# Interleaving the next head pair's q/k projections with the current pair's scores, and splitting row statistics and stack-load semaphores to match

A Trainium2 kernel in raw Bass, reviewed for correctness before it was run.

## The reference

~~~python
import numpy as np
import jax
import jax.numpy as jnp
def _softmax(x, axis=-1):
    return jax.nn.softmax(x, axis=axis)
def _gelu(x):
    return jax.nn.gelu(x, approximate=True)
def _silu(x):
    return jax.nn.silu(x)
def _sigmoid(x):
    return jax.nn.sigmoid(x)
def _layernorm(x, axis=-1, eps=1e-05):
    m = jnp.mean(x, axis=axis, keepdims=True)
    v = jnp.var(x, axis=axis, keepdims=True)
    return (x - m) / jnp.sqrt(v + eps)
def _scatter_add(tgt, idx, src, axis=0):
    return tgt.at[idx].add(src)
def _segment_sum(src, seg, n):
    return jax.ops.segment_sum(src, seg, n)
kernel_name = 'mk_seq_postln_d1_jaxref_r8_964969'
def setup_inputs(seed: int=0):
    np.random.seed(seed)
    _w = jnp.asarray
    def _L0_attn_setup():
        import jax, jax.numpy as jnp
        import numpy as np
        B, T, C = (64, 32, 128)
        N_HEAD, HEAD_SIZE, KV_RANK = (16, 64, 128)
        BLOCK_SIZE = 32
        key = jax.random.key(seed)
        ks = jax.random.split(key, 5)
        HD = N_HEAD * HEAD_SIZE
        def init(k, shape):
            fan_in = shape[0]
            bound = 1.0 / np.sqrt(fan_in)
            return jax.random.uniform(k, shape, jnp.float32, -bound, bound)
        return {'x': jax.random.normal(ks[0], (B, T, C), jnp.float32), 'w_kv_down': init(ks[1], (C, KV_RANK)), 'w_kv_up': init(ks[2], (KV_RANK, 2 * HD)), 'w_q': init(ks[3], (C, HD)), 'w_out': init(ks[4], (HD, C))}
    _L0_attn_in = _L0_attn_setup()
    def _L0_ffn_setup():
        import jax, jax.numpy as jnp
        import numpy as np
        BLOCK = 16
        _GRID = jnp.array([0.0, 0.5, 1.0, 1.5, 2.0, 3.0, 4.0, 6.0], dtype=jnp.float32)
        _MID = jnp.array([0.25, 0.75, 1.25, 1.75, 2.5, 3.5, 5.0], dtype=jnp.float32)
        def fp4_quant_dequant(x):
            shape = x.shape
            xb = x.reshape(shape[:-1] + (shape[-1] // BLOCK, BLOCK))
            scale = jnp.max(jnp.abs(xb), axis=-1, keepdims=True) / 6.0
            scale = jnp.maximum(scale, jnp.float32(1e-12))
            xn = xb / scale
            idx = jnp.searchsorted(_MID, jnp.abs(xn))
            q = _GRID[idx] * jnp.sign(xn) * scale
            return q.reshape(shape)
        def fp4_linear(x, w):
            xq = fp4_quant_dequant(x)
            wq = fp4_quant_dequant(w)
            return jnp.einsum('bsk,nk->bsn', xq, wq)
        key = jax.random.key(seed)
        k1, k2, k3, k4 = jax.random.split(key, 4)
        H, I = (128, 352)
        x = jax.random.normal(k1, (4, 512, H), dtype=jnp.float32)
        w_gate = jax.random.normal(k2, (I, H), dtype=jnp.float32) * 0.02
        w_up = jax.random.normal(k3, (I, H), dtype=jnp.float32) * 0.02
        w_down = jax.random.normal(k4, (H, I), dtype=jnp.float32) * 0.02
        return {'x': x, 'w_gate': w_gate, 'w_up': w_up, 'w_down': w_down}
    _L0_ffn_in = _L0_ffn_setup()
    _d = {'L0_attn_x': _L0_attn_in['x'], 'L0_attn_w_kv_down': _L0_attn_in['w_kv_down'], 'L0_attn_w_kv_up': _L0_attn_in['w_kv_up'], 'L0_attn_w_q': _L0_attn_in['w_q'], 'L0_attn_w_out': _L0_attn_in['w_out'], 'L0_ffn_w_gate': _L0_ffn_in['w_gate'], 'L0_ffn_w_up': _L0_ffn_in['w_up'], 'L0_ffn_w_down': _L0_ffn_in['w_down']}
    _x0 = _d['L0_attn_x']
    _d['L0_attn_x'] = jax.random.normal(jax.random.fold_in(jax.random.key(seed), 1), (1, 2048, 128), dtype=_x0.dtype)
    del _x0
    return _d
def reference(L0_attn_x, L0_attn_w_kv_down, L0_attn_w_kv_up, L0_attn_w_q, L0_attn_w_out, L0_ffn_w_gate, L0_ffn_w_up, L0_ffn_w_down):
    def _L0_attn_ref(x, w_kv_down, w_kv_up, w_q, w_out):
        import jax, jax.numpy as jnp
        import numpy as np
        B, T, C = (64, 32, 128)
        N_HEAD, HEAD_SIZE, KV_RANK = (16, 64, 128)
        BLOCK_SIZE = 32
        Bx, Tx, Cx = x.shape
        HD = N_HEAD * HEAD_SIZE
        latent_kv = x @ w_kv_down
        kv = latent_kv @ w_kv_up
        k, v = (kv[..., :HD], kv[..., HD:])
        k = k.reshape(Bx, Tx, N_HEAD, HEAD_SIZE)
        v = v.reshape(Bx, Tx, N_HEAD, HEAD_SIZE)
        q = (x @ w_q).reshape(Bx, Tx, N_HEAD, HEAD_SIZE)
        scale = HEAD_SIZE ** (-0.5)
        att = jnp.einsum('bqhd,bkhd->bhqk', q, k) * scale
        causal = jnp.tril(jnp.ones((Tx, Tx), dtype=bool))
        att = jnp.where(causal, att, -jnp.inf)
        att = jax.nn.softmax(att, axis=-1)
        y = jnp.einsum('bhqk,bkhd->bqhd', att, v)
        y = y.reshape(Bx, Tx, HD)
        return y @ w_out
    def _L0_ffn_ref(x, w_gate, w_up, w_down):
        import jax, jax.numpy as jnp
        import numpy as np
        BLOCK = 16
        _GRID = jnp.array([0.0, 0.5, 1.0, 1.5, 2.0, 3.0, 4.0, 6.0], dtype=jnp.float32)
        _MID = jnp.array([0.25, 0.75, 1.25, 1.75, 2.5, 3.5, 5.0], dtype=jnp.float32)
        def fp4_quant_dequant(x):
            shape = x.shape
            xb = x.reshape(shape[:-1] + (shape[-1] // BLOCK, BLOCK))
            scale = jnp.max(jnp.abs(xb), axis=-1, keepdims=True) / 6.0
            scale = jnp.maximum(scale, jnp.float32(1e-12))
            xn = xb / scale
            idx = jnp.searchsorted(_MID, jnp.abs(xn))
            q = _GRID[idx] * jnp.sign(xn) * scale
            return q.reshape(shape)
        def fp4_linear(x, w):
            xq = fp4_quant_dequant(x)
            wq = fp4_quant_dequant(w)
            return jnp.einsum('bsk,nk->bsn', xq, wq)
        gate = fp4_linear(x, w_gate)
        y = fp4_linear(x, w_up)
        h = jax.nn.silu(gate) * y
        return fp4_linear(h, w_down)
    x = L0_attn_x
    x = _layernorm(x + _L0_attn_ref(x, L0_attn_w_kv_down, L0_attn_w_kv_up, L0_attn_w_q, L0_attn_w_out), axis=-1)
    x = _layernorm(x + _L0_ffn_ref(x, L0_ffn_w_gate, L0_ffn_w_up, L0_ffn_w_down), axis=-1)
    return x
_drawn_inputs = setup_inputs
def setup_inputs(seed=0):
    import zlib
    import numpy as np
    out = dict(_drawn_inputs(seed))
    spreads = {}
    factors = {'L0_attn_w_kv_down': 4.28,
     'L0_attn_w_kv_up': 4.173,
     'L0_attn_w_q': 8.0,
     'L0_attn_w_out': 4.515,
     'L0_ffn_w_gate': 5.556,
     'L0_ffn_w_up': 5.286,
     'L0_ffn_w_down': 5.302}
    for name, (base, spread) in spreads.items():
        noise = np.random.default_rng([zlib.crc32(name.encode()), seed]).standard_normal(out[name].shape)
        drawn = base * np.exp(spread * noise) if base else spread * noise
        out[name] = jnp.asarray(drawn.astype(out[name].dtype))
    for name, factor in factors.items():
        out[name] = (out[name] * factor).astype(out[name].dtype)
    return out
~~~

## The kernel before

This version passed the check below.

Parts that the change does not touch are left out, as marked.

~~~python
import concourse.bass as bass
from concourse import mybir
from contextlib import ExitStack
F32 = mybir.dt.float32
F32R = mybir.dt.float32r
BF16 = mybir.dt.bfloat16
U32 = mybir.dt.uint32
ALU = mybir.AluOpType
ACT = mybir.ActivationFunctionType
AX = mybir.AxisListType
P = 128
T = 2048
C = 128
NT = T // P
HEADS, HEAD = 16, 64
HD = HEADS * HEAD
PAIRS = HEADS // 2
SCALE = HEAD ** -0.5
GT = 2
NG = NT // GT
GQ = GT * P
CH = 1024
BANK = 512
FF = 352
BLK = 16
FFK = [(0, 128), (128, 128), (256, 96)]
EPS = 1e-5
MASKED = -3.0e38
FP4_MAX = 6.0
HALF_MAGIC = 1.5 * 2 ** 22
SPLITTER = 2.0 ** 22 + 1
BELOW_ONE = 1.0 - 2.0 ** -23
def chunks(i):
    width = (i + 1) * P
    return [(a, min(CH, width - a)) for a in range(0, width, CH)]
def row_slots(i):
    out = []
    for c, (a, n) in enumerate(chunks(i)):
        out += [((0, c), (1, c))] if n <= BANK else [((0, c),), ((1, c),)]
    return out
LAG = 4
TURN_AGE, OUT_AGE = 3, 3
FEED_S, FEED_T = 5, 3
ACT_LATE, DVE_LATE = 3, 0
GAP = 4
QSTEPS = 10
def feed_chains():
    wait = [("gap",)] * GAP
    steps = []
    for g in range(NG + 1):
        first, second = [], []
        if g < NG:
            first += [("norm", 0, g, s) for s in range(3)] + wait + [("norm", 0, g, 3), ("abs", 0, g)]
            first += [("quant", 0, g, s) for s in range(QSTEPS)] + wait + [("turn", 0, g), ("product", g)]
        if g > 0:
            second += [("abs", 1, g - 1)] + [("quant", 1, g - 1, s) for s in range(QSTEPS)] + wait
            second += [("turn", 1, g - 1), ("sum", g - 1)] + [("norm", 1, g - 1, s) for s in range(3)]
            second += wait + [("norm", 1, g - 1, 3)]
        for k in range(max(len(first), len(second))):
            steps += first[k:k + 1] + second[k:k + 1]
    return steps
def pair_plan(last):
    plan = []
    waiting = []
    owed = []
    feed = feed_chains() if last else []
    turned = [0]
    def take():
        _, item, _ = waiting.pop(0)
        if item[0] in ("up", "down"):
            pay()
        plan.append(item)
        if item[0] == "M" and item[2] == GT * item[1] + GT - 1:
            waiting.insert(0, [0, ("O", item[1]), None])
        if item[0] == "up":
            owed.append(("product", item[1]))
# ... lines 77 to 81 left out
    def turning():
        while any(w[2] is not None and w[2] <= turned[0] - 3 for w in waiting):
            take()
        turned[0] += 1
    def grow(n):
        for w in waiting:
            w[0] += n
        while waiting and waiting[0][0] >= (OUT_AGE if waiting[0][1][0] == "O" else TURN_AGE):
            take()
    def put(it):
        if it[0] in ("V", "S", "P"):
            pay()
# ... lines 94 to 97 left out
        if it[0] == "T":
            waiting.append([0, ("M",) + it[1:], turned[0] - 1])
        feed_some({"T": FEED_T, "S": FEED_S}.get(it[0], 0), False)
    def feed_some(n, draining):
        for _ in range(n):
# ... lines 103 to 105 left out
            if it[:2] == ("norm", 0) and it[3] == 0 and ("O", it[2]) not in plan:
                return
            if it[0] in ("product", "sum"):
                reader = ({"product": "up", "sum": "down"}[it[0]], it[1])
                while draining and reader not in plan:
                    take()
                if reader not in plan:
                    return
                if it in owed:
                    pay()
                feed.pop(0)
                continue
            feed.pop(0)
            if it[0] == "gap":
                continue
            for _ in range(1 + it[1] if it[0] == "turn" else 0):
                turning()
            plan.append(it)
            if it[0] == "turn":
                grow(1 + it[1])
                waiting.append([0, (("up", "down")[it[1]], it[2]), turned[0] - 1 - it[1]])
    put(("V", 0))
    put(("V", 1))
    turns, norm = [], None
    for g in range(NG):
        slots = []
        for i in range(GT * g, GT * (g + 1)):
            for k, parts in enumerate(row_slots(i)):
                slots.append(("S", i, parts))
                if k == 0 and norm is not None:
                    slots.append(("N", norm))
            norm = i
        n = sum(s[0] == "S" for s in slots)
        lag = min(LAG, n - 1)
        k = done = 0
        for s in slots:
            put(s)
            k += s[0] == "S"
            want = len(turns) * max(0, k - lag) // (n - lag)
            while done < want:
                put(turns[done])
                done += 1
        turns = [("T", g, j) for j in range(GT * g + GT)]
    tail = [] if last else [("P", "q", 0), ("P", "q", 1), ("P", "k", 0), ("P", "k", 1)]
    for t in tail[:1] + [("N", NT - 1)] + tail[1:]:
        put(t)
    for t in turns:
        put(t)
    if last:
        while ("O", NG - 1) not in plan:
            take()
    while feed:
        feed_some(1, True)
    while waiting:
        take()
    pay()
    return plan
def later(plan, kind, turns):
    out, held, passed = [], None, 0
    for it in plan:
        if held and (it[0] in ("S", "V", "P", "N", "up", "down", "product", "sum") or passed == turns):
            out.append(held)
            held = None
        if it[0] == kind and turns:
            held, passed = it, 0
            continue
        if it[0] == "T":
            passed += 1
        out.append(it)
    return out + ([held] if held else [])
def numbers(plan):
    slot, turn, chunk, scaled = {}, {}, {}, {}
    ns = nt = nc_ = nn = 0
    for it in plan:
        if it[0] in ("V", "S", "P"):
            slot[it] = ns
            ns += 1
        if it[0] == "S":
            chunk[it] = nc_
            nc_ += 1
        if it[0] == "T":
            turn[it[1:]] = nt
            nt += 1
        if it[0] == "N":
            for c in range(len(chunks(it[1]))):
                for h in range(2):
                    nn += 1
# ... lines 193 to 205 left out
def block_kernel(nc, x, w_kv_down, w_kv_up, w_q, w_out, w_gate, w_up, w_down, out):
    pair = pair_plan(False)
    final = pair_plan(True)
    SLOT, TURN, CHUNK, SCALED = numbers(pair)
    FSLOT, FTURN, FCHUNK, FSCALED = numbers(final)
    HEAD_SLOTS = 10
    CHUNKS = sum(len(row_slots(i)) for i in range(NT))
    SLOTS = 2 + CHUNKS + 4
    TURNS = sum(GT * g + GT for g in range(NG))
    assert SLOTS % 2 == 0 and TURNS % 3 == 0
    NORMS = sum(2 * len(chunks(i)) for i in range(NT))
    TWO = [i for i in range(NT) if len(chunks(i)) == 2]
    LAST = PAIRS - 1
    x_t = x.rearrange("a (n p) c -> p (a n) c", p=P)
    out_t = out.rearrange("a (n p) c -> p (a n) c", p=P)
    with ExitStack() as ctx:
        def sb(name, shape, dt=F32):
            return ctx.enter_context(nc.sbuf_tensor(name, shape, dt))
        def psum(name, shape, dt=F32):
            return ctx.enter_context(nc.psum_tensor(name, shape, dt))
        def sem(name):
            return ctx.enter_context(nc.semaphore(name))
# ... lines 228 to 264 left out
        WIDE = (GT * C, 6 * C)
# ... lines 266 to 271 left out
        mv = [sb(f"mv{w}", [P, NG, GT, 2]) for w in range(2)]
        veps = [sb(f"veps{w}", [P, NG, GT]) for w in range(2)]
        rstd = [sb(f"rstd{w}", [P, NG, GT]) for w in range(2)]
        neg_half = sb("neg_half", [P, GT])
        z2 = [sb(f"z2{k}", [P, GT, C]) for k in range(2)]
        res = [sb(f"res{k}", [P, GT, C]) for k in range(2)]
        slots = [psum(f"slot{b}", [P, 2, BANK]) for b in range(2)]
        tp = [psum(f"tp{b}", [P, 2, GQ]) for b in range(3)]
        yo_ps = psum("yo_ps", [P, 2, GQ])
# ... lines 281 to 285 left out
        wo_loaded = sem("wo_loaded")
        ffw_loaded = sem("ffw_loaded")
        consts_made = sem("consts_made")
        consts_cast = sem("consts_cast")
        rows_cleared = sem("rows_cleared")
        slot_filled = sem("slot_filled")
        slot_free = [sem(f"slot_free{b}") for b in range(2)]
        max_ready = sem("max_ready")
        high_ready = sem("high_ready")
        stacks_loaded = sem("stacks_loaded")
        stat_step = sem("stat_step")
        shift_ready = sem("shift_ready")
        factor_ready = sem("factor_ready")
        scales_ready = sem("scales_ready")
        rows_begun = sem("rows_begun")
        rows_scaled = sem("rows_scaled")
        turn_filled = sem("turn_filled")
        turn_copied = [sem(f"turn_copied{k}") for k in range(3)]
        y_filled = sem("y_filled")
        y_copied = sem("y_copied")
        o_filled = sem("o_filled")
# ... lines 307 to 334 left out
        def _(sp):
            for k in range(2):
                sp.dma_start(resid[:, k * 8:(k + 1) * 8, :], x_t[:, k * 8:(k + 1) * 8, :]).then_inc(x_loaded, 16)
            sp.dma_start(w_d[:, :], w_kv_down).then_inc(wd_loaded, 16)
            def load_qk(p):
                sp.dma_start(w_qp[:, :], w_q[:, bass.ds(p * P, P)]).then_inc(wqk_loaded, 16)
                sp.dma_start(w_kp[:, :], w_kv_up[:, bass.ds(p * P, P)]).then_inc(wqk_loaded, 16)
            def load_v(p):
                sp.dma_start(w_vp[:, :], w_kv_up[:, bass.ds(p * P + HD, P)]).then_inc(wv_loaded, 16)
            def load_o(p):
                sp.dma_start(w_op[:, :], w_out[bass.ds(p * P, P), :]).then_inc(wo_loaded, 16)
            def move_halves(w, s, b, uses):
                sp.wait_ge(slot_free[b], uses)
                cols = slice(s * CH, (s + 1) * CH)
                up, down = slice(0, HEAD), slice(HEAD, P)
                if w == "q":
                    moves = [(q_st[0], down, q_lo, up), (q_st[1], up, q_lo, down)]
                else:
                    moves = [(k_st[0], down, k_sw[0], up), (k_sw[0], down, k_st[0], up),
                             (k_st[1], up, k_sw[1], down), (k_sw[1], up, k_st[1], down)]
                for to, a, frm, b in moves:
                    sp.dma_start(to[a, cols].bitcast(F32), frm[b, cols].bitcast(F32)).then_inc(stacks_loaded, 16)
            load_qk(0)
            load_v(0)
            load_o(0)
            for w in "qk":
                for s in range(2):
                    move_halves(w, s, s, {"q": 3, "k": 4}[w])
            def body(p):
                sp.wait_ge(slot_filled, slot_at(p, 0))
                load_qk(p + 1)
                sp.wait_ge(slot_filled, slot_at(p, 2))
                load_v(p + 1)
                for it in pair:
                    if it[0] == "P":
                        move_halves(it[1], it[2], SLOT[it] % 2, free_at(p, SLOT[it]) + 1)
                sp.wait_ge(o_filled, p * NG + NG)
                load_o(p + 1)
            with sp.Fori(0, LAST) as p:
                body(p)
            for g in range(NG):
                sp.wait_ge(res_ready, g + 1)
                sp.dma_start(out_t[:, g * GT:(g + 1) * GT, :], res[g % 2][:, :, :]).then_inc(stored[g % 2], 16)
            for k in range(2):
                sp.wait_ge(stored[k], 16 * (NG // 2))
        @block.gpsimd
        def _(pool):
# ... lines 382 to 389 left out
            def scale_rows(p, i):
                pool.wait_ge(scales_ready, p * NT + i + 1)
                pool.sem_inc(rows_begun, 1)
                buf = probs[(i // GT) % 2]
# ... lines 394 to 424 left out
        def _(act):
            def xT_copy(s):
                act.wait_ge(slot_filled, s + 1)
                act.copy(xT[:, s * CH:(s + 1) * CH], slots[s % 2][:, :, :]).then_inc(slot_free[s % 2], 1)
            def latent_copy(s):
                act.wait_ge(slot_filled, 2 + s + 1)
                act.copy(latT[:, s * CH:(s + 1) * CH], slots[s % 2][:, :, :]).then_inc(slot_free[s % 2], 1)
            def high_parts(p, w, s, filled, b):
                act.wait_ge(slot_filled, filled + 1)
                stack = q_st if w == "q" else k_st
# ... lines 435 to 440 left out
            def values(p, s):
                act.wait_ge(slot_filled, slot_at(p, s) + 1)
                act.copy(v[:, s * 8:(s + 1) * 8, :], slots[s % 2][:, :, :]).then_inc(slot_free[s % 2], 1)
            def exp_chunk(p, it, n, k):
                _, i, parts = it
                act.wait_ge(max_ready, p * CHUNKS + k + 1)
                for b, (h, c) in enumerate(parts):
                    a, width = chunks(i)[c]
                    scores = slots[n % 2][:, b:, :].rearrange("p a b -> p (a b)")[:, 0:width]
                    ins = act.activation(probs[(i // GT) % 2][:, i % GT, h, a:a + width], scores, ACT.Exp,
                                         bias=negmax[:, i, h, c:c + 1], scale=1.0,
                                         accum_out=rowsum[:, i, h, c:c + 1])
                ins.then_inc(slot_free[n % 2], 1)
            def factors(p, i):
                act.wait_ge(shift_ready, p * len(TWO) + TWO.index(i) + 1)
                act.activation(factor[:, i, :, :], shift[:, i, :, :], ACT.Exp).then_inc(factor_ready, 1)
            def turn_copy(p, g, j, n):
                act.wait_ge(turn_filled, p * TURNS + n + 1)
                lo = 0 if j <= GT * g else P
                act.copy(turned[n % 3][:, :, lo:GQ], tp[n % 3][:, :, lo:GQ]).then_inc(turn_copied[n % 3], 1)
            def y_copy(p, g):
                act.wait_ge(y_filled, p * NG + g + 1)
                act.copy(yT[g % 2][:, :], y_ps).then_inc(y_copied, 1)
            def body(p, plan, slot, turn, chunk):
                for it in plan:
                    if it[0] == "V":
                        values(p, it[1])
                    elif it[0] == "S":
                        exp_chunk(p, it, slot[it], chunk[it])
                    elif it[0] == "N" and it[1] in TWO:
                        factors(p, it[1])
                    elif it[0] == "T" and turn[it[1:]] % 3 != 2:
                        turn_copy(p, it[1], it[2], turn[it[1:]])
                    elif it[0] == "M" and it[2] == GT * it[1] + GT - 1:
                        y_copy(p, it[1])
                    elif it[0] == "P":
                        high_parts(p + 1, it[1], it[2], slot_at(p, slot[it]), slot[it] % 2)
                    elif it[0] == "abs":
                        w, g = it[1:]
                        if w == 0:
                            act.wait_ge(input_normed, g + 1)
                            magnitudes(0, g, flat(zn[g % 3]), GT * C)
                        else:
                            for t in range(GT):
                                m = slot[("up", g, t)]
                                act.wait_ge(slot_free[m % 2], free_at(p, m) + 1)
                            magnitudes(1, 2 + g, flat(hid[g % 2]), GT * FF)
                    elif it[0] == "turn":
                        feed_turned(p, it, turn)
                    elif it[0] == "up":
                        feed_gate(p, it[1], slot)
            def magnitudes(w, q, src, n):
                if q > 0:
                    act.wait_ge(quantised[w], q)
                act.activation(mag[w][:, 0:n], src, ACT.Abs).then_inc(mag_ready[w], 1)
            def feed_turned(p, it, turn):
                for t in range(1 + it[1]):
# ... lines 498 to 501 left out
                    else:
                        to, bank = flat(turned[n % 3]), flat(tp[n % 3])
                        act.copy(to[:, 0:256], bank[:, 0:256])
                        act.copy(to[0:96, 256:384], bank[0:96, 256:384]).then_inc(turn_copied[n % 3], 1)
            def feed_gate(p, g, slot):
                for t in range(GT):
                    m = slot[("up", g, t)]
                    act.wait_ge(slot_filled, slot_at(p, m) + 1)
                    act.activation(gate_s[g % 2][:, t, :], slots[m % 2][:, 0, 0:FF],
                                   ACT.Silu).then_inc(silu_ready, 1)
            act.dma_start(wgu_n[:, 0:2, :], w_gate[0:256, :].rearrange("(n p) c -> p n c", p=P)).then_inc(ffw_loaded, 16)
            act.dma_start(wgu_n[0:96, 2, :], w_gate[256:FF, :]).then_inc(ffw_loaded, 16)
            act.dma_start(wgu_n[:, 3:5, :], w_up[0:256, :].rearrange("(n p) c -> p n c", p=P)).then_inc(ffw_loaded, 16)
            act.dma_start(wgu_n[0:96, 5, :], w_up[256:FF, :]).then_inc(ffw_loaded, 16)
            act.dma_start(wd_n[:, :], w_down).then_inc(ffw_loaded, 16)
            act.wait_ge(ffw_loaded, 16 * 5)
            act.wait_ge(rows_cleared, 2)
            magnitudes(1, 0, flat(wgu_n), 6 * C)
            act.sem_inc(turn_copied[0], 1)
            act.sem_inc(turn_copied[1], 1)
            act.sem_inc(y_copied, 1)
            xT_copy(0)
            xT_copy(1)
            magnitudes(1, 1, wd_n[:, :], FF)
            latent_copy(0)
            latent_copy(1)
            for w in "qk":
                for s in range(2):
                    high_parts(0, w, s, 4 + {"q": 0, "k": 2}[w] + s, s)
            act.wait_ge(slot_filled, 9)
            act.copy(wgu_T[:, :, :], slots[0][:, :, 0:FF]).then_inc(slot_free[0], 1)
            act.wait_ge(slot_filled, 10)
            act.copy(flat(wd_T)[:, 0:256], slots[1][:, 0, 0:256])
            act.copy(wd_T[0:96, 2, :], slots[1][0:96, 0, 256:384]).then_inc(slot_free[1], 1)
            with act.Fori(0, LAST) as p:
                body(p, later(pair, "S", ACT_LATE), SLOT, TURN, CHUNK)
            body(LAST, later(final, "S", ACT_LATE), FSLOT, FTURN, FCHUNK)
        @block.vector
        def _(dve):
            dve.memset(wgu_n[96:P, 2, :], 0.0).then_inc(rows_cleared, 1)
            dve.memset(wgu_n[96:P, 5, :], 0.0).then_inc(rows_cleared, 1)
            dve.wait_ge(consts_made, 5)
            dve.tensor_copy(ident_b[:, :], ident[:, :]).then_inc(consts_cast, 1)
            dve.tensor_copy(mask_b[:, :], mask[:, :]).then_inc(consts_cast, 1)
            dve.sem_inc(turn_copied[2], 1)
            dve.sem_inc(o_added, 1)
            def low_parts(p, w, s, b):
                n = {"q": 0, "k": 2}[w] + s
                cols = slice(s * CH, (s + 1) * CH)
                scale = SCALE if w == "q" else 1.0
                stack = q_st if w == "q" else k_st
                dve.wait_ge(high_ready, p * 8 + 2 * n + 2)
                ps = slots[b][:, :, :].rearrange("p a b -> p (a b)")
                for h in range(2):
                    rows = slice(h * HEAD, (h + 1) * HEAD)
                    to = q_lo if w == "q" else k_sw[h]
                    ins = dve.scalar_tensor_tensor(out=to[rows, cols], in0=ps[rows, :], scalar=scale,
                                                   in1=stack[h][rows, cols].bitcast(F32),
                                                   op0=ALU.mult, op1=ALU.subtract)
                ins.then_inc(slot_free[b], 1)
            def chunk_max(p, it, n):
                _, i, parts = it
                h, c = parts[0]
                width = chunks(i)[c][1]
                dve.wait_ge(slot_filled, slot_at(p, n) + 1)
                if len(parts) == 2:
                    to, frm = negmax[:, i, :, c], slots[n % 2][:, :, 0:width]
                else:
                    to = negmax[:, i, h, c:c + 1]
                    frm = slots[n % 2][:, :, :].rearrange("p a b -> p (a b)")[:, 0:width]
                dve.tensor_reduce(to, frm, AX.X, ALU.max, negate=True).then_inc(max_ready, 1)
            def shifts(p, i, k):
                base = p * (4 * len(TWO)) + 4 * TWO.index(i)
                dve.wait_ge(max_ready, p * CHUNKS + k + 1)
                dve.tensor_reduce(lowest[:, i, :], negmax[:, i, :, :], AX.X, ALU.min).then_inc(stat_step, 1)
                dve.wait_ge(stat_step, base + 1)
                dve.tensor_tensor(shift[:, i, :, :], lowest[:, i, :].unsqueeze(2).to_broadcast([P, 2, 2]),
                                  negmax[:, i, :, :], ALU.subtract).then_inc(shift_ready, 1)
            def row_scales(p, i, n):
                base = p * (4 * len(TWO))
                if i not in TWO:
                    dve.wait_ge(slot_free[n % 2], free_at(p, n) + 1)
                    dve.reciprocal(scales[:, i, :, 0], rowsum[:, i, :, 0]).then_inc(scales_ready, 1)
                    return
                base = base + 4 * TWO.index(i)
                dve.wait_ge(factor_ready, p * len(TWO) + TWO.index(i) + 1)
                dve.tensor_tensor(part[:, i, :, :], factor[:, i, :, :], rowsum[:, i, :, :],
                                  ALU.mult).then_inc(stat_step, 1)
                dve.wait_ge(stat_step, base + 2)
                dve.tensor_reduce(total[:, i, :], part[:, i, :, :], AX.X, ALU.add).then_inc(stat_step, 1)
                dve.wait_ge(stat_step, base + 3)
                dve.reciprocal(inverse[:, i, :], total[:, i, :]).then_inc(stat_step, 1)
                dve.wait_ge(stat_step, base + 4)
                dve.tensor_tensor(scales[:, i, :, :], factor[:, i, :, :],
                                  inverse[:, i, :].unsqueeze(2).to_broadcast([P, 2, 2]),
                                  ALU.mult).then_inc(scales_ready, 1)
            def turn_copy(p, g, j, n):
                dve.wait_ge(turn_filled, p * TURNS + n + 1)
                lo = 0 if j <= GT * g else P
                dve.tensor_copy(turned[n % 3][:, :, lo:GQ], tp[n % 3][:, :, lo:GQ]).then_inc(turn_copied[n % 3], 1)
            def add_output(p, g):
                dve.wait_ge(o_filled, p * NG + g + 1)
                dst = resid[:, g * GT:(g + 1) * GT, :].rearrange("p a b -> p (a b)")
                dve.tensor_tensor(dst, o_ps, dst, ALU.add).then_inc(o_added, 1)
            def quantise(w, q, src, n, s):
                nb = n // BLK
                def blocks(t):
                    return t[:, 0:n].rearrange("p (b k) -> p b k", k=BLK)
                a, b, c = (t[w][:, 0:n] for t in (mag, qb, qc))
                top, scale = amax[w][:, 0:nb], qscale[w][:, 0:nb]
                if s == 0:
                    dve.wait_ge(mag_ready[w], q + 1)
                    dve.tensor_reduce(top, blocks(mag[w]), AX.X, ALU.max).then_inc(quant_step[w], 1)
                    return
                dve.wait_ge(quant_step[w], (QSTEPS - 1) * q + s)
                if s == 1:
# ... lines 618 to 642 left out
            def layer_norm(w, g, s):
                src = resid[:, g * GT:(g + 1) * GT, :] if w == 0 else z2[g % 2]
                dst = zn[g % 3] if w == 0 else res[g % 2]
                if s == 0:
                    if w == 0:
                        dve.wait_ge(o_added, os_added(LAST, g + 1))
                    else:
                        m = FSLOT[("down", g)]
                        dve.wait_ge(slot_free[m % 2], free_at(LAST, m) + 1)
                    for t in range(GT):
                        dve.bn_stats(stats[w][:, g, t, :], src[:, t, :]).then_inc(norm_step[w], 1)
# ... lines 654 to 657 left out
                elif s == 2:
                    dve.wait_ge(norm_step[w], 4 * g + 4)
                    dve.tensor_scalar(veps[w][:, g, :], mv[w][:, g, :, 1], EPS, None,
                                      ALU.add).then_inc(var_ready[w], 1)
                else:
                    dve.wait_ge(rstd_ready[w], g + 1)
                    if w == 1 and g >= 2:
                        dve.wait_ge(stored[g % 2], 16 * (g // 2))
                    for t in range(GT):
# ... lines 667 to 669 left out
            def product(p, g, slot):
                for t in range(GT):
                    m = slot[("up", g, t)]
                    dve.wait_ge(silu_ready, GT * g + t + 1)
                    ins = dve.tensor_tensor(hid[g % 2][:, t, :], slots[m % 2][:, 1, 0:FF], gate_s[g % 2][:, t, :],
                                            ALU.mult)
                    ins.then_inc(slot_free[m % 2], 1)
            def output_sum(p, g, slot):
                m = slot[("down", g)]
                dve.wait_ge(slot_filled, slot_at(p, m) + 1)
                dve.tensor_tensor(z2[g % 2][:, :, :], slots[m % 2][:, :, 0:C], zn[g % 3][:, :, :],
                                  ALU.add).then_inc(slot_free[m % 2], 1)
            def body(p, plan, slot, turn, chunk):
                for it in plan:
                    if it[0] == "S":
                        chunk_max(p, it, slot[it])
                    elif it[0] == "N":
                        i = it[1]
                        s = ("S", i, row_slots(i)[-1])
                        if i in TWO:
                            shifts(p, i, chunk[s])
                        row_scales(p, i, slot[s])
                    elif it[0] == "T" and turn[it[1:]] % 3 == 2:
                        turn_copy(p, it[1], it[2], turn[it[1:]])
                    elif it[0] == "O":
                        add_output(p, it[1])
                    elif it[0] == "P":
                        low_parts(p + 1, it[1], it[2], slot[it] % 2)
                    elif it[0] == "norm":
                        layer_norm(*it[1:])
                    elif it[0] == "quant":
                        w, g, s = it[1:]
                        quantise(w, (0, 2)[w] + g, flat((zn[g % 3], hid[g % 2])[w]), (GT * C, GT * FF)[w], s)
                    elif it[0] == "product":
                        product(p, it[1], slot)
                    elif it[0] == "sum":
                        output_sum(p, it[1], slot)
            for s in range(QSTEPS):
                quantise(1, 0, flat(wgu_n), 6 * C, s)
            for s in range(QSTEPS):
                quantise(1, 1, wd_n[:, :], FF, s)
            for w in "qk":
                for s in range(2):
                    low_parts(0, w, s, s)
            with dve.Fori(0, LAST) as p:
                body(p, later(pair, "S", DVE_LATE), SLOT, TURN, CHUNK)
            body(LAST, later(final, "S", DVE_LATE), FSLOT, FTURN, FCHUNK)
        @block.tensor
        def _(pe):
            def slot_reusable(p, n):
                pe.wait_ge(slot_free[n % 2], free_at(p, n))
            def project(w, s, b, lhs, rhs):
                for k in range(2):
                    a = s * CH + k * BANK
                    ins = pe.matmul(slots[b][:, k, :], lhs[:, :], rhs[:, a:a + BANK], start=True, stop=True)
                ins.then_inc(slot_filled, 1)
            def values(p, s, n):
                slot_reusable(p, n)
                pe.wait_ge(wv_loaded, (p + 1) * 16)
                for t in range(8):
                    j = s * 8 + t
                    ins = pe.matmul(slots[n % 2][:, t // 4, (t % 4) * P:(t % 4 + 1) * P],
                                    latT[:, j * P:(j + 1) * P], w_vp[:, :], start=True, stop=True)
                ins.then_inc(slot_filled, 1)
            def scores(p, it, n):
# ... lines 735 to 778 left out
            def turn_weights():
                pe.wait_ge(quantised[1], 1)
                pe.wait_ge(slot_free[0], 4)
                for w in range(2):
                    for k, (a, m) in enumerate(FFK):
                        ins = pe.transpose(slots[0][:, w, a:a + m], wgu_n[0:m, 3 * w + k, :], ident[0:m, 0:m])
                ins.then_inc(slot_filled, 1)
                pe.wait_ge(quantised[1], 2)
                pe.wait_ge(slot_free[1], 4)
                for k, (a, m) in enumerate(FFK):
                    ins = pe.transpose(slots[1][0:m, 0, k * P:(k + 1) * P], wd_n[:, a:a + m], ident[:, :])
                ins.then_inc(slot_filled, 1)
            def feed_turn(p, w, g, turns):
                pe.wait_ge(quantised[w], (0, 2)[w] + g + 1)
                for t in range(1 + w):
# ... lines 794 to 802 left out
                    ins.then_inc(turn_filled, 1)
            def feed_up(p, g, slot, turns):
                n = turns[("turn", 0, g, 0)]
                pe.wait_ge(turn_copied[n % 3], turns_copied(p, n))
                for t in range(GT):
                    m = slot[("up", g, t)]
                    slot_reusable(p, m)
                    for k in range(2):
                        ins = pe.matmul(slots[m % 2][:, k, 0:FF], turned[n % 3][:, 0, t * P:(t + 1) * P],
                                        wgu_T[:, k, :], start=True, stop=True)
                    ins.then_inc(slot_filled, 1)
            def feed_down(p, g, slot, turns):
                m = slot[("down", g)]
                slot_reusable(p, m)
                for t in range(GT):
                    n = turns[("turn", 1, g, t)]
                    pe.wait_ge(turn_copied[n % 3], turns_copied(p, n))
                    for k, (a, w) in enumerate(FFK):
                        ins = pe.matmul(slots[m % 2][:, t, 0:C], flat(turned[n % 3])[0:w, k * P:(k + 1) * P],
                                        wd_T[0:w, k, :], start=(k == 0), stop=(k == 2))
                ins.then_inc(slot_filled, 1)
            def body(p, plan, slot, turns, scaled):
                for it in plan:
                    if it[0] == "V":
                        values(p, it[1], slot[it])
                    elif it[0] == "S":
                        if it[1] == 0:
                            pe.wait_ge(stacks_loaded, (p + 1) * (16 * 12))
                        scores(p, it, slot[it])
                    elif it[0] == "T":
                        g, j = it[1:]
                        turn(p, g, j, turns[(g, j)], scaled)
                    elif it[0] == "M":
                        g, j = it[1:]
                        if j == 0:
                            pe.wait_ge(o_added, os_added(p, g))
                            if g == 0:
                                pe.wait_ge(slot_free[1], free_at(p, 1) + 1)
                        times_values(p, g, j, turns[(g, j)])
                    elif it[0] == "O":
                        project_out(p, it[1])
                    elif it[0] == "P":
                        slot_reusable(p, slot[it])
                        if it[1:] == ("q", 0):
                            pe.wait_ge(wqk_loaded, (p + 2) * 32)
                        w, rhs = (w_qp, xT) if it[1] == "q" else (w_kp, latT)
                        project(it[1], it[2], slot[it] % 2, w, rhs)
                    elif it[0] == "turn":
                        feed_turn(p, it[1], it[2], turns)
                    elif it[0] == "up":
                        feed_up(p, it[1], slot, turns)
                    elif it[0] == "down":
                        feed_down(p, it[1], slot, turns)
            pe.wait_ge(consts_made, 5)
            for s in range(2):
                pe.wait_ge(x_loaded, 32)
                for t in range(8):
                    ins = pe.transpose(slots[s][:, t // 4, (t % 4) * P:(t % 4 + 1) * P], resid[:, s * 8 + t, :],
                                       ident[:, :])
                ins.then_inc(slot_filled, 1)
            pe.wait_ge(wd_loaded, 16)
            for s in range(2):
                pe.wait_ge(slot_free[s], 1)
                project("l", s, s, w_d, xT)
            pe.wait_ge(wqk_loaded, 32)
            for s in range(2):
                pe.wait_ge(slot_free[s], 2)
                project("q", s, s, w_qp, xT)
            for s in range(2):
                pe.wait_ge(slot_free[s], 3)
                project("k", s, s, w_kp, latT)
            turn_weights()
            pe.wait_ge(consts_cast, 2)
            with pe.Fori(0, LAST) as p:
                body(p, pair, SLOT, TURN, SCALED)
            body(LAST, final, FSLOT, FTURN, FSCALED)
_INS = ["L0_attn_x", "L0_attn_w_kv_down", "L0_attn_w_kv_up", "L0_attn_w_q", "L0_attn_w_out",
        "L0_ffn_w_gate", "L0_ffn_w_up", "L0_ffn_w_down"]
_OUTS = [((1, 2048, 128), "float32")]
def kernel(**inputs):
# ... lines 883 to 888 left out
    for name in _INS:
        a = _np.ascontiguousarray(inputs[name])
        arrays[f"in_{name}_dram"] = a
        args.append(nc.dram_tensor(f"in_{name}_dram", a.shape, _mybir.dt.from_np(a.dtype), kind="ExternalInput").ap())
    for i, (shape, dtype) in enumerate(_OUTS):
        dt = _mybir.dt.from_np(_np.dtype(dtype))
        args.append(nc.dram_tensor(f"out_{i}_dram", shape, dt, kind="ExternalOutput").ap())
# ... lines 896 to 900 left out
~~~

## The change

The change hides the next head pair's q and k projections behind the attention work of the current pair instead of running all four at the end. Projections go in the order q0, k0, q1, k1. The first is issued during row group 5, when columns 0..1023 of q are no longer needed, and the others are spread through the tail, with four turns held back to fill it. `stacks_loaded` becomes one semaphore per column half, so early rows wait only for their own half. A new plan item `F` brings the shift and factor work of two-chunk rows forward, right behind their last score chunk.

~~~diff
--- before.py
+++ after.py
@@ -41,8 +41,10 @@
 LAG = 4
 TURN_AGE, OUT_AGE = 3, 3
 FEED_S, FEED_T = 5, 3
 ACT_LATE, DVE_LATE = 3, 0
+FIRST_P, KEEP, P_AFTER = 5, 4, 4
+PROJECTIONS = [("q", 0), ("k", 0), ("q", 1), ("k", 1)]
 GAP = 4
 QSTEPS = 10
 def feed_chains():
     wait = [("gap",)] * GAP
@@ -126,13 +128,16 @@
                 waiting.append([0, (("up", "down")[it[1]], it[2]), turned[0] - 1 - it[1]])
     put(("V", 0))
     put(("V", 1))
     turns, norm = [], None
+    parts_of = [] if last else [("P",) + w for w in PROJECTIONS]
     for g in range(NG):
         slots = []
         for i in range(GT * g, GT * (g + 1)):
             for k, parts in enumerate(row_slots(i)):
                 slots.append(("S", i, parts))
+                if k == len(row_slots(i)) - 1 and len(chunks(i)) == 2:
+                    slots.append(("F", i))
                 if k == 0 and norm is not None:
                     slots.append(("N", norm))
             norm = i
         n = sum(s[0] == "S" for s in slots)
@@ -140,18 +145,24 @@
         k = done = 0
         for s in slots:
             put(s)
             k += s[0] == "S"
-            want = len(turns) * max(0, k - lag) // (n - lag)
+            if parts_of and g == FIRST_P and k == n - 2:
+                put(parts_of.pop(0))
+            most = len(turns) - (KEEP if g == NG - 1 else 0)
+            want = most * max(0, k - lag) // (n - lag)
             while done < want:
                 put(turns[done])
                 done += 1
+        left = turns[done:]
         turns = [("T", g, j) for j in range(GT * g + GT)]
-    tail = [] if last else [("P", "q", 0), ("P", "q", 1), ("P", "k", 0), ("P", "k", 1)]
-    for t in tail[:1] + [("N", NT - 1)] + tail[1:]:
+    for t in parts_of[:1] + [("N", NT - 1)] + left + parts_of[1:2]:
         put(t)
-    for t in turns:
+    del parts_of[:2]
+    for k, t in enumerate(turns):
         put(t)
+        if parts_of and k >= P_AFTER:
+            put(parts_of.pop(0))
     if last:
         while ("O", NG - 1) not in plan:
             take()
     while feed:
@@ -160,20 +171,23 @@
         take()
     pay()
     return plan
 def later(plan, kind, turns):
-    out, held, passed = [], None, 0
+    out, held, passed = [], [], 0
     for it in plan:
+        if held and it[0] == "F":
+            held.append(it)
+            continue
         if held and (it[0] in ("S", "V", "P", "N", "up", "down", "product", "sum") or passed == turns):
-            out.append(held)
-            held = None
+            out += held
+            held = []
         if it[0] == kind and turns:
-            held, passed = it, 0
+            held, passed = [it], 0
             continue
         if it[0] == "T":
             passed += 1
         out.append(it)
-    return out + ([held] if held else [])
+    return out + held
 def numbers(plan):
     slot, turn, chunk, scaled = {}, {}, {}, {}
     ns = nt = nc_ = nn = 0
     for it in plan:
@@ -291,10 +305,11 @@
         slot_filled = sem("slot_filled")
         slot_free = [sem(f"slot_free{b}") for b in range(2)]
         max_ready = sem("max_ready")
         high_ready = sem("high_ready")
-        stacks_loaded = sem("stacks_loaded")
+        stacks_loaded = [sem(f"stacks_loaded{s}") for s in range(2)]
         stat_step = sem("stat_step")
+        lowest_ready = sem("lowest_ready")
         shift_ready = sem("shift_ready")
         factor_ready = sem("factor_ready")
         scales_ready = sem("scales_ready")
         rows_begun = sem("rows_begun")
@@ -352,15 +367,14 @@
                 else:
                     moves = [(k_st[0], down, k_sw[0], up), (k_sw[0], down, k_st[0], up),
                              (k_st[1], up, k_sw[1], down), (k_sw[1], up, k_st[1], down)]
                 for to, a, frm, b in moves:
-                    sp.dma_start(to[a, cols].bitcast(F32), frm[b, cols].bitcast(F32)).then_inc(stacks_loaded, 16)
+                    sp.dma_start(to[a, cols].bitcast(F32), frm[b, cols].bitcast(F32)).then_inc(stacks_loaded[s], 16)
             load_qk(0)
             load_v(0)
             load_o(0)
-            for w in "qk":
-                for s in range(2):
-                    move_halves(w, s, s, {"q": 3, "k": 4}[w])
+            for n, (w, s) in enumerate(PROJECTIONS):
+                move_halves(w, s, n % 2, 3 + n // 2)
             def body(p):
                 sp.wait_ge(slot_filled, slot_at(p, 0))
                 load_qk(p + 1)
                 sp.wait_ge(slot_filled, slot_at(p, 2))
@@ -466,9 +480,9 @@
                     if it[0] == "V":
                         values(p, it[1])
                     elif it[0] == "S":
                         exp_chunk(p, it, slot[it], chunk[it])
-                    elif it[0] == "N" and it[1] in TWO:
+                    elif it[0] == "F":
                         factors(p, it[1])
                     elif it[0] == "T" and turn[it[1:]] % 3 != 2:
                         turn_copy(p, it[1], it[2], turn[it[1:]])
                     elif it[0] == "M" and it[2] == GT * it[1] + GT - 1:
@@ -521,14 +535,14 @@
             act.sem_inc(turn_copied[1], 1)
             act.sem_inc(y_copied, 1)
             xT_copy(0)
             xT_copy(1)
-            magnitudes(1, 1, wd_n[:, :], FF)
             latent_copy(0)
             latent_copy(1)
-            for w in "qk":
-                for s in range(2):
-                    high_parts(0, w, s, 4 + {"q": 0, "k": 2}[w] + s, s)
+            for n, (w, s) in enumerate(PROJECTIONS):
+                high_parts(0, w, s, 4 + n, n % 2)
+                if n == 1:
+                    magnitudes(1, 1, wd_n[:, :], FF)
             act.wait_ge(slot_filled, 9)
             act.copy(wgu_T[:, :, :], slots[0][:, :, 0:FF]).then_inc(slot_free[0], 1)
             act.wait_ge(slot_filled, 10)
             act.copy(flat(wd_T)[:, 0:256], slots[1][:, 0, 0:256])
@@ -545,9 +559,9 @@
             dve.tensor_copy(mask_b[:, :], mask[:, :]).then_inc(consts_cast, 1)
             dve.sem_inc(turn_copied[2], 1)
             dve.sem_inc(o_added, 1)
             def low_parts(p, w, s, b):
-                n = {"q": 0, "k": 2}[w] + s
+                n = PROJECTIONS.index((w, s))
                 cols = slice(s * CH, (s + 1) * CH)
                 scale = SCALE if w == "q" else 1.0
                 stack = q_st if w == "q" else k_st
                 dve.wait_ge(high_ready, p * 8 + 2 * n + 2)
@@ -570,29 +584,27 @@
                     to = negmax[:, i, h, c:c + 1]
                     frm = slots[n % 2][:, :, :].rearrange("p a b -> p (a b)")[:, 0:width]
                 dve.tensor_reduce(to, frm, AX.X, ALU.max, negate=True).then_inc(max_ready, 1)
             def shifts(p, i, k):
-                base = p * (4 * len(TWO)) + 4 * TWO.index(i)
                 dve.wait_ge(max_ready, p * CHUNKS + k + 1)
-                dve.tensor_reduce(lowest[:, i, :], negmax[:, i, :, :], AX.X, ALU.min).then_inc(stat_step, 1)
-                dve.wait_ge(stat_step, base + 1)
+                dve.tensor_reduce(lowest[:, i, :], negmax[:, i, :, :], AX.X, ALU.min).then_inc(lowest_ready, 1)
+                dve.wait_ge(lowest_ready, p * len(TWO) + TWO.index(i) + 1)
                 dve.tensor_tensor(shift[:, i, :, :], lowest[:, i, :].unsqueeze(2).to_broadcast([P, 2, 2]),
                                   negmax[:, i, :, :], ALU.subtract).then_inc(shift_ready, 1)
             def row_scales(p, i, n):
-                base = p * (4 * len(TWO))
                 if i not in TWO:
                     dve.wait_ge(slot_free[n % 2], free_at(p, n) + 1)
                     dve.reciprocal(scales[:, i, :, 0], rowsum[:, i, :, 0]).then_inc(scales_ready, 1)
                     return
-                base = base + 4 * TWO.index(i)
+                base = p * (3 * len(TWO)) + 3 * TWO.index(i)
                 dve.wait_ge(factor_ready, p * len(TWO) + TWO.index(i) + 1)
                 dve.tensor_tensor(part[:, i, :, :], factor[:, i, :, :], rowsum[:, i, :, :],
                                   ALU.mult).then_inc(stat_step, 1)
+                dve.wait_ge(stat_step, base + 1)
+                dve.tensor_reduce(total[:, i, :], part[:, i, :, :], AX.X, ALU.add).then_inc(stat_step, 1)
                 dve.wait_ge(stat_step, base + 2)
-                dve.tensor_reduce(total[:, i, :], part[:, i, :, :], AX.X, ALU.add).then_inc(stat_step, 1)
+                dve.reciprocal(inverse[:, i, :], total[:, i, :]).then_inc(stat_step, 1)
                 dve.wait_ge(stat_step, base + 3)
-                dve.reciprocal(inverse[:, i, :], total[:, i, :]).then_inc(stat_step, 1)
-                dve.wait_ge(stat_step, base + 4)
                 dve.tensor_tensor(scales[:, i, :, :], factor[:, i, :, :],
                                   inverse[:, i, :].unsqueeze(2).to_broadcast([P, 2, 2]),
                                   ALU.mult).then_inc(scales_ready, 1)
             def turn_copy(p, g, j, n):
@@ -682,14 +694,12 @@
             def body(p, plan, slot, turn, chunk):
                 for it in plan:
                     if it[0] == "S":
                         chunk_max(p, it, slot[it])
+                    elif it[0] == "F":
+                        shifts(p, it[1], chunk[("S", it[1], row_slots(it[1])[-1])])
                     elif it[0] == "N":
-                        i = it[1]
-                        s = ("S", i, row_slots(i)[-1])
-                        if i in TWO:
-                            shifts(p, i, chunk[s])
-                        row_scales(p, i, slot[s])
+                        row_scales(p, it[1], slot[("S", it[1], row_slots(it[1])[-1])])
                     elif it[0] == "T" and turn[it[1:]] % 3 == 2:
                         turn_copy(p, it[1], it[2], turn[it[1:]])
                     elif it[0] == "O":
                         add_output(p, it[1])
@@ -705,13 +715,12 @@
                     elif it[0] == "sum":
                         output_sum(p, it[1], slot)
             for s in range(QSTEPS):
                 quantise(1, 0, flat(wgu_n), 6 * C, s)
+            for n, (w, s) in enumerate(PROJECTIONS):
+                low_parts(0, w, s, n % 2)
             for s in range(QSTEPS):
                 quantise(1, 1, wd_n[:, :], FF, s)
-            for w in "qk":
-                for s in range(2):
-                    low_parts(0, w, s, s)
             with dve.Fori(0, LAST) as p:
                 body(p, later(pair, "S", DVE_LATE), SLOT, TURN, CHUNK)
             body(LAST, later(final, "S", DVE_LATE), FSLOT, FTURN, FCHUNK)
         @block.tensor
@@ -825,10 +834,10 @@
                 for it in plan:
                     if it[0] == "V":
                         values(p, it[1], slot[it])
                     elif it[0] == "S":
-                        if it[1] == 0:
-                            pe.wait_ge(stacks_loaded, (p + 1) * (16 * 12))
+                        if it[1] in (0, NT // 2) and it[2][0] == (0, 0):
+                            pe.wait_ge(stacks_loaded[it[1] // (NT // 2)], (p + 1) * (16 * 6))
                         scores(p, it, slot[it])
                     elif it[0] == "T":
                         g, j = it[1:]
                         turn(p, g, j, turns[(g, j)], scaled)
@@ -864,14 +873,11 @@
             for s in range(2):
                 pe.wait_ge(slot_free[s], 1)
                 project("l", s, s, w_d, xT)
             pe.wait_ge(wqk_loaded, 32)
-            for s in range(2):
-                pe.wait_ge(slot_free[s], 2)
-                project("q", s, s, w_qp, xT)
-            for s in range(2):
-                pe.wait_ge(slot_free[s], 3)
-                project("k", s, s, w_kp, latT)
+            for n, (w, s) in enumerate(PROJECTIONS):
+                pe.wait_ge(slot_free[n % 2], 2 + n // 2)
+                project(w, s, n % 2, *((w_qp, xT) if w == "q" else (w_kp, latT)))
             turn_weights()
             pe.wait_ge(consts_cast, 2)
             with pe.Fori(0, LAST) as p:
                 body(p, pair, SLOT, TURN, SCALED)
~~~

## The check

The check is the build for the chip, then a run in the instruction-level simulator with its race detector on. The run must end, and the outputs must be finite and agree with the reference within bounds. The ways it can end:

A. it passes
B. a data race: two accesses to the same memory (SBUF, PSUM or DRAM) that nothing orders, a PSUM bank conflict among them
C. a semaphore race: a wait that different increments can meet, or an increment or clear that is not ordered with a wait and can change what the wait sees
D. deadlock or hang: instructions wait on each other for ever, whether the build finds the cycle, the simulator stops, or the run times out
E. NaN or inf turns up in an output or on the way
F. wrong values: finite, but they differ from the reference by more than the check allows
G. a read of memory that was never written or still holds another tile's data, or an access out of bounds
H. the build refuses the kernel: no space, an operand or instruction that the hardware rules do not allow, or a check of the builder such as low-precision accumulation
I. the chip stops the program with an error

## The review, before the run

**Stacks `q_st`, `k_st`, `q_lo`, `k_sw` (highest risk).** These have one copy for all pairs. `stack[h][rows, cols]` is indexed by head and column, never by pair parity. ACT (`high_parts`), DVE (`low_parts`) and SP's `move_halves` write them; PE scores read them. A projection may therefore run only when no later score of this pair reads its columns. For q0 that holds after row 7. For k0 it holds only after row 15's chunk 0 scores, because every row ≥ 8 reads k columns 0..1023 in chunk 0.

Placement is decided by `if parts_of and g == FIRST_P and k == n - 2: put(parts_of.pop(0))`. This is tested for every item of `slots`, while `k` advances only on S.
- Group 5 holds rows 10 and 11, with widths 1408 and 1536. Their second chunks are 384 and 512, both ≤ BANK, so each row has 3 slots and n = 6.
- The list is S10a, N9, S10b, S10c, F10, S11a, N10, S11b, S11c, F11.
- After S11a, k = 4 = n − 2, and `("P","q",0)` goes out.
- The next item is N10. k is still 4, `parts_of` is not empty, and `("P","k",0)` goes out as well.

The tail then gets q1, N15, the four kept turns and k1, and the `P_AFTER` branch never fires. So the next pair's k0 is projected before S11b, S11c and all of rows 12 to 15.

**Is that overwrite ordered?** Let k0 have slot m; then q0 is m−1 and S11b is m+1.
- ACT's `high_parts` for k0 waits only for `slot_filled` of m. PE's S11b waits only for `slot_free` of m−1, which is q0's `low_parts`. No turn falls between them, since `want` is 0 at k = 4. ACT's write of `k_st` columns 0..1023 and S11b's read are unordered.
- S11c waits for k0's `low_parts`. That same increment releases SP's four DMAs into `k_st` and `k_sw`. PE waits on `stacks_loaded[0]` only at the next pair's row 0, so those DMAs race with the scores of rows 11 to 15.

This happens in trip p = 0. Ordering alone would not repair it: the scores would use the next pair's keys.

**Checked and found safe.**
- q0 at group 5: the last readers are rows ≤ 7. ACT waits on `slot_filled`, and the Trainium skill's "TensorE: Matmul & The Clock Gate" says matmuls complete in program order.
- `stacks_loaded[s]`: 2 q moves and 4 k moves per half give 96 per pair, matching `(p + 1) * (16 * 6)`. Rows 0 and 8 wait at part `(0, 0)`, and row 8 is the first to touch half 1.
- `high_ready`: two per projection; `PROJECTIONS.index` agrees with plan order even with k0 misplaced.
- `slot_free`: one increment per use. All four P items are still emitted, so SLOTS stays `2 + CHUNKS + 4`, and every engine takes buffer parity from `slot[it]`.
- Prologue: q0/k0/q1/k1 use buffers 0/1/0/1 with waits 2, 2, 3, 3. `turn_weights` still sees 4 frees per buffer. The moved `magnitudes(1, 1, …)` needs `quantised[1] >= 1`, which GpSimd's `finish` produces once DVE's `quantise(1, 0, …)`, placed ahead of its `low_parts`, is done.
- `w_qp`/`w_kp`: loaded at `slot_at(p, 0)`, after the previous pair's last P; q0 waits `(p + 2) * 32`.
- `F`: `later` keeps it behind its held S, so factors follow the exps. `lowest_ready` counts one per two-chunk row and `stat_step` three, matching the waits.
- `left`: empty for groups below 7 and four turns for group 7; turn order is unchanged.
- No wait cycle found: SP handles P items in plan order, and ACT flushes a held S at P.
- Shapes, dtypes and numerics are unchanged.

**Least trust:** the `k == n - 2` insertion in `pair_plan`. The race detector should report the `k_st` conflict before the outputs are compared.

A 4%, B 84%, C 2%, D 3%, E 1%, F 5%, G 0.5%, H 0.3%, I 0.2%.
Forecast: B.

## The result

The version failed with a data race.

~~~text
RaceCondition: Single-core race (core 0)
READ(k_st1) without proper synchronization with prior op WRITE(k_st1) which is Activation instruction #78, but this READ is only synchronized with Activation instructions through #76.
Prior Instruction I-677 : ACT Activation out=[dt.float32r@k_st1_set+131072:[[2048, 64], [1, 1024]]] in=[dt.float32@slot1_set+65536:[[1024, 64], [1, 1024]], 0, 1, 0] func=ActivationFunctionType.Copy  update:S[high_ready]++1
Current Instruction I-3177 :  PE Matmult wait:S[slot_free0]>=R[PE_tmp_3174] out=[dt.float32@slot0_set:[[1024, 128], [1, 512]]] in=[dt.float32r@k_st1_set:[[2048, 128], [1, 512]], dt.float32r@q_st1_set+1408:[[2048, 128], [1, 128]]] start_tensor_calc=True stop_tensor_calc=False tile_size=(128, 128) tile_position=(0, 0) 
~~~

## The repair

A later version passed the same check. Against the failing version:

~~~diff
--- before.py
+++ after.py
@@ -140,19 +140,19 @@
                 if k == 0 and norm is not None:
                     slots.append(("N", norm))
             norm = i
         n = sum(s[0] == "S" for s in slots)
         lag = min(LAG, n - 1)
         k = done = 0
         for s in slots:
             put(s)
             k += s[0] == "S"
-            if parts_of and g == FIRST_P and k == n - 2:
+            if s[0] == "S" and parts_of and g == FIRST_P and k == n - 2:
                 put(parts_of.pop(0))
             most = len(turns) - (KEEP if g == NG - 1 else 0)
             want = most * max(0, k - lag) // (n - lag)
             while done < want:
                 put(turns[done])
                 done += 1
         left = turns[done:]
         turns = [("T", g, j) for j in range(GT * g + GT)]
     for t in parts_of[:1] + [("N", NT - 1)] + left + parts_of[1:2]:
~~~

## Why

**The fault.** In `pair_plan`, the line `if parts_of and g == FIRST_P and k == n - 2:` with `put(parts_of.pop(0))` runs for every item of `slots`. The counter beside it, `k += s[0] == "S"`, moves only on score items. While `parts_of` is not empty, the condition therefore stays true through any non-score item between the matching score and the next score.

Group 5 has rows 10 and 11, each with three score slots, so n = 6. Row 11's first slot S11a is followed by `("N", 10)`. At S11a, k becomes 4 and `("P", "q", 0)` is emitted. At N10, k is still 4 and `parts_of` is not empty, so `("P", "k", 0)` is emitted too. S11b, row 11's `((1, 0),)`, comes only after both.

**How the message arises.** Slots before row 10 number 2 + 4 + 8 + 6 = 20. S10a to S10c take 20 to 22 and S11a takes 23. Then q0 takes 24 (buffer 0), k0 takes 25 (buffer 1) and S11b takes 26 (buffer 0).

The message agrees on each point:
- The write is an ACT Copy from `slot1` into rows 64 to 127, columns 0 to 1023, of `k_st1`. That is k0's high part for head 1.
- The read is a PE matmul into `slot0` that takes columns 0 to 511 of `k_st1`, with `q_st1` at column 1408 = 11 × 128. That is S11b, head 1 of row 11.
- The PE wait is on `slot_free0`, which for slot 26 asks for the release of slot 24, q0's `low_parts`.

q0's `low_parts` waits for both high parts of q0, and through them PE knows ACT's progress. k0's two high parts come next on ACT. This fits "only synchronized with Activation instructions through #76" against a write at #78. Which two instructions #75 and #76 are is inferred from the plan, not printed.

ACT, for its part, waits in the printed lines of `high_parts` only for k0's own `slot_filled`, which PE raises before S11b. So nothing orders ACT's write with S11b's read in either direction.

**Not only ordering.** S11c, slot 27, waits for the release of k0's slot 25, so it and every later score follow k0's write. Chunk 0 of rows 12 to 15 would then be scored against the next pair's keys, and the four `move_halves` copies of k0 would be unordered with those scores as well. The run stopped at the first conflict, so neither effect was shown.

**The repair.** Its single changed line adds `s[0] == "S" and` to the condition. N10 no longer matches, and S11a alone pops q0. Three projections are left: k0 goes ahead of N15, after the last score; q1 goes after `left`; k1 is put by the `P_AFTER` branch, which in the failing version never fired.

PE then issues k0 behind every score of the pair, and ACT's wait on k0's `slot_filled` orders its write after all those reads. This is a cure: the plan changes, while no wait is added and no checker setting is changed. Since that version passes, the split `stacks_loaded`, `lowest_ready`, the `F` items and the new prologue order needed no change.

**Not settled.** The message does not name the loop trip; the plan is the same in every trip of the `Fori`.

## On a chip

Yes, it would do harm: ACT could replace `k_st` while S11b reads it, and by the code's own waits row 12 onward would read the next pair's keys in chunk 0, giving wrong attention scores. This rests on the code and on the Trainium skill's "Trainium Architecture — The Big Picture", which says that engines run in parallel and synchronise only through semaphores; no chip run is shown.

## The review in hindsight

The review was right in letter, cause and place. The deciding step was to write out group 5's list item by item, "S11a, N10, S11b", and to notice that "`k` advances only on S", so the condition holds twice.

It then asked what S11b really waits for and found q0's release rather than k0's. The tool reported that very pair: ACT's high part of k0 against row 11's head-1 score in buffer 0. It also saw that a wait alone would not help, because the scores would use the next pair's keys. The repair fits that, since it moves the projection and adds no wait.

No real flaw stands out. The conflict it described with SP's copies was not reported by the run and remains unconfirmed, and its trip p = 0 is not named in the message.

## What to carry to other kernels

When a schedule is built by a loop over mixed items and an insertion is triggered by a counter that only some items advance, list the items around the trigger and count how often the condition holds. When work for the next round is moved ahead into single-copy buffers, find the last reader of each buffer's columns and confirm that the new place lies behind it and that a wait orders the write after that read. Then check which earlier use a slot wait names: with two alternating buffers it covers the use two slots back, not the one just before.
